# A change to a kernel

A Trainium2 kernel in raw Bass. Each change is traced through the code before it is run; then its result is given, and at the end why.

## The inputs

The reference program's inputs, by name, type and shape:

~~~text
x: float32 [4, 512, 512]
ctx_1024: float32 [4, 512, 256]
L0_xattn_in_proj_w: float32 [512, 256]
L0_xattn_conv_w: float32 [512, 1, 4]
L0_xattn_conv_b: float32 [512]
L0_xattn_x_proj_w: float32 [48, 512]
L0_xattn_dt_proj_w: float32 [512, 16]
L0_xattn_dt_proj_b: float32 [512]
L0_xattn_A_log: float32 [512, 16]
L0_xattn_D: float32 [512]
L0_ffn_gate_w: float32 [16, 512]
L0_ffn_sgate_w: float32 [1, 512]
L0_ffn_w13: float32 [16, 704, 512]
L0_ffn_w2: float32 [16, 512, 352]
L0_ffn_shared_gate_up_w: float32 [2816, 512]
L0_ffn_shared_down_w: float32 [512, 1408]
L1_xattn_in_proj_w: float32 [512, 256]
L1_xattn_conv_w: float32 [512, 4]
L1_xattn_conv_b: float32 [512]
L1_xattn_x_proj_w: float32 [48, 512]
L1_xattn_dt_proj_w: float32 [512, 16]
L1_xattn_dt_proj_b: float32 [512]
L1_xattn_A_log: float32 [512, 16]
L1_xattn_D: float32 [512]
L1_ffn_w_gate: float32 [2048, 512]
L1_ffn_w_up: float32 [2048, 512]
L1_ffn_w_down: float32 [512, 2048]
~~~

## The kernel

This version passes the check below. Parts that the changes do not touch are left out, as marked.

~~~python
import concourse.bass as bass
from concourse import mybir
from contextlib import ExitStack
F32 = mybir.dt.float32
F16 = mybir.dt.float16
BF16 = mybir.dt.bfloat16
I32 = mybir.dt.int32
U32 = mybir.dt.uint32
ALU = mybir.AluOpType
ACT = mybir.ActivationFunctionType
AX = mybir.AxisListType
ds = bass.ds
P = 128
B, L, H = 4, 512, 512
T = B * L
TT = T // P
DM = 256
DI, NS, DC, DR = 512, 16, 4, 16
KC = DI // P
HC = KC // 2
HK = H // P
E, TOPK, IE = 16, 4, 352
ISH = 1408
NSH = ISH // IE
NSTEP = T * TOPK // P + E
# ... lines 26 to 28 left out
WS = 256.0
# ... lines 30 to 33 left out
R = 4
# ... lines 35 to 38 left out
STEPS = 2 * NS
# ... lines 40 to 45 left out
    def sb(self, name, shape, dt=F32):
        return self.ctx.enter_context(self.nc.sbuf_tensor(f"{self.tag}_{name}", shape, dt))
    def ps(self, name, shape, dt=F32):
        return self.ctx.enter_context(self.nc.psum_tensor(f"{self.tag}_{name}", shape, dt))
    def sem(self, name):
        self.sems.append(self.ctx.enter_context(self.nc.semaphore(f"{self.tag}_{name}")))
        return self.sems[-1]
    def clear(self):
        with self.nc.Block() as block:
            @block.sync
            def _(sp):
                for s in self.sems:
                    sp.sem_clear(s)
# ... lines 59 to 67 stand in the diff
        self.cw = m.sb("cw", [P, KC, DC])
        self.cb = m.sb("cb", [P, KC])
        self.db = m.sb("db", [P, KC])
        self.alog = m.sb("alog", [P, KC, NS])
        self.A = m.sb("A", [P, KC, NS])
        self.Dv = m.sb("Dv", [P, KC])
        self.ident = m.sb("ident", [P, P])
        self.U = m.sb("U", [P, dbl, KC, L])
        self.dlt = m.sb("dlt", [P, dbl, KC, L])
        self.du = m.sb("du", [P, dbl, KC, L])
        self.bc3 = m.sb("bc3", [96, dbl, L], BF16)
        self.low = m.sb("low", [P, L])
        self.Cs = m.sb("Cs", [P, R, L])
        self.dA = m.sb("dA", [P, ring, HC, L])
# ... lines 82 to 87 stand in the diff
        else:
            self.acc = m.sb("acc", [P, KC, L])[:]
            self.tmp = m.sb("tmp", [P, KC, L])[:]
        self.bu = m.ps("bu", [P, HC, L])
        self.pB = m.ps("pB", [P, L])
        self.pC = m.ps("pC", [P, L]) if alone else self.pB
        self.pY = [m.ps(f"pY{k}", [P, L]) for k in range(HC)] if alone else None
        self.pw = [m.ps(f"pw{i}", [P, L]) for i in range(2)] if alone else [self.bu[:, k, :] for k in range(2)]
        self.loaded = m.sem("loaded")
        self.cx_in = m.sem("cx_in")
# ... lines 98 to 103 stand in the diff
        self.u_rdy = m.sem("u_rdy")
        self.xp_rdy = m.sem("xp_rdy")
        self.dts_rdy = m.sem("dts_rdy")
        self.bc_split = m.sem("bc_split")
        self.dtz_rdy = m.sem("dtz_rdy")
        self.ar_rdy = m.sem("ar_rdy")
# ... lines 110 to 113 left out
        self.d_step = m.sem("d_step")
# ... lines 115 to 125 left out
        self.y_dram = m.sem("y_dram")
    def load(self, sp):
        d, l = self.d, self.l
        for dst, src in [(self.ident[:], d["ident"]), (self.sel[:], d["sel"]),
                         (self.w_in[:], d[f"w_in{l}"].rearrange("(k p) n -> p k n", p=P)),
                         (self.w_x[:], d[f"w_x{l}"].rearrange("(k p) n -> p k n", p=P)),
                         (self.w_up[96:96 + DR, :], d[f"w_up{l}"]),
                         (self.cw[:], d[f"cw{l}"].rearrange("(k p) n -> p k n", p=P)),
# ... lines 134 to 143 stand in the diff
            sp.wait_ge(self.y_out, 2 * b + 2)
        else:
            sp.wait_ge(self.acc_done, (b + 1) * STEPS + R)
        sp.dma_start(y_ssm[b * L:(b + 1) * L, :].rearrange("(k p) n -> p k n", p=P),
                     self.U[:, b % self.dbl, :, :]).then_inc(self.y_dram, 16)
# ... lines 149 to 170 stand in the diff
        mm.then_inc(self.xp_rdy, 1)
    def pe_dt(self, pe, b, c):
        pe.wait_ge(self.dts_rdy, b + 1)
        if c == 1:
            pe.wait_ge(self.bc_split, 5 * (b + 1))
        if c >= 2:
            pe.wait_ge(self.ar_rdy, b * KC + c - 1)
        self.nc.tensor.matmul(self.pw[(c + 1) % 2][:], self.w_up[96:96 + DR, c * P:(c + 1) * P],
                              self.low[96:96 + DR, :], start=True, stop=True).then_inc(self.dtz_rdy, 1)
    def pe_spread_b(self, pe, b, s, n):
        pe.wait_ge(self.bu_done, s + 1)
        if not self.alone:
            pe.wait_ge(self.c_evac, s + 1)
        self.nc.tensor.matmul(self.pB[:], self.sel[:, ds(n, 1), :], self.bc3[:, b % self.dbl, :],
                              start=True, stop=True).then_inc(self.b_rdy, 1)
    def pe_spread_c(self, pe, b, s, n):
        if self.alone:
# ... lines 188 to 190 left out
        self.nc.tensor.matmul(self.pC[:], self.sel[:, ds(n + NS, 1), :], self.bc3[:, b % self.dbl, :],
                              start=True, stop=True).then_inc(self.c_rdy, 1)
    def pe_y_init(self, pe, b, half):
        if 2 * b + half > 0:
            pe.wait_ge(self.y_out, 2 * b + half)
        for k in range(HC):
            mm = self.nc.tensor.matmul(self.pY[k][:], self.diagD[:, half * HC + k, :],
                                       self.U[:, b % self.dbl, half * HC + k, :],
                                       start=True, stop=False, skip_group_check=True)
        mm.then_inc(self.y_init, 1)
    def pe_sum(self, pe, s, j, last=False):
        pe.wait_ge(self.prod_done, s + 1 + R)
        for k in range(HC):
            mm = self.nc.tensor.matmul(self.pY[k][:], self.ident[:], self.hs[:, j, k, :],
                                       start=False, stop=last, skip_group_check=True)
# ... lines 206 to 212 stand in the diff
        act.sem_inc(self.c_evac, 1)
        act.wait_ge(self.a_neg, 1)
        act.wait_ge(self.diag_rdy, KC + 1 if self.alone else 1)
    def act_conv(self, act, b, c):
        act.wait_ge(self.in_rdy, b * KC + c + 1)
        if b:
            act.wait_ge(self.d_step, 3 * b)
            if not self.alone:
# ... lines 221 to 226 stand in the diff
            act.wait_ge(self.y_dram, 16 * (b - self.dbl + 1))
        self.nc.scalar.activation(self.U[:, b % self.dbl, :, :], self.acc, ACT.Silu).then_inc(self.u_rdy, 1)
    def act_dt(self, act, b):
        act.wait_ge(self.xp_rdy, b + 1)
# ... lines 231 to 238 stand in the diff
    def act_e(self, act, b):
        act.wait_ge(self.ar_rdy, (b + 1) * KC)
        self.nc.scalar.activation(self.acc, self.acc, ACT.Exp, scale=-1.0).then_inc(self.e_rdy, 1)
    def act_ln(self, act, b):
        act.wait_ge(self.q_rdy, b + 1)
        self.nc.scalar.activation(self.tmp, self.tmp, ACT.Ln, bias=1.0).then_inc(self.ln_rdy, 1)
# ... lines 245 to 248 left out
    def act_exp(self, act, b, half, s, n, j):
        nc, q = self.nc, j % self.ring
        act.wait_ge(self.scan_done, s + 1)
        for k in range(HC):
            c = half * HC + k
            ex = nc.scalar.activation(self.dA[:, q, k, 1:L], self.dlt[:, b % self.dbl, c, 1:L], ACT.Exp,
                                      scale=self.A[:, c, ds(n, 1)])
        ex.then_inc(self.exp_rdy, 1)
    def act_y(self, act, b, half):
        act.wait_ge(self.sum_done, (2 * b + half + 1) * NS + R)
        for k in range(HC):
            cp = self.nc.scalar.copy(self.U[:, b % self.dbl, half * HC + k, :], self.pY[k][:])
# ... lines 261 to 267 stand in the diff
        nc.vector.memset(self.dA[:, :, :, 0:1], 0.0).then_inc(self.diag_rdy, 1)
        dve.sem_inc(self.bu_done, 1)
        dve.sem_inc(self.scan_done, self.ring)
    def dve_conv(self, dve, b, c):
        g, acc, cw = b * KC + c, self.acc, self.cw
        dve.wait_ge(self.conv_a, g + 1)
        for t in range(1, DC):
            if t > 1:
                dve.wait_ge(self.conv_v, 3 * g + t - 1)
            self.nc.vector.scalar_tensor_tensor(
                out=acc[:, c, t:L], in0=self.pw[c % 2][:, 0:L - t], scalar=cw[:, c, DC - 1 - t:DC - t],
                in1=acc[:, c, t:L], op0=ALU.mult, op1=ALU.add).then_inc(self.conv_v, 1)
    def dve_split(self, dve, b):
        V, q, part, rest, ps = self.nc.vector, 5 * b, self.bc3[:, b % self.dbl, :], self.low[64:96, :], self.pw[0]
# ... lines 282 to 284 left out
        V.tensor_tensor(rest, ps[64:96, :], part[64:96, :], ALU.subtract).then_inc(self.bc_split, 1)
        V.tensor_tensor(part[32:64, :], ps[32:64, :], part[32:64, :], ALU.subtract).then_inc(self.bc_split, 1)
# ... lines 287 to 289 left out
        V.tensor_tensor(part[64:96, :], rest, part[64:96, :], ALU.subtract).then_inc(self.bc_split, 1)
    def dve_t(self, dve, b):
# ... lines 292 to 295 left out
        V.tensor_tensor(self.acc, self.acc, self.tmp, ALU.subtract).then_inc(self.q_rdy, 1)
    def dve_delta(self, dve, b):
        V, D_ = self.nc.vector, self.dlt[:, b % self.dbl, :, :]
        dve.wait_ge(self.q_rdy, b + 1)
        V.tensor_tensor(D_, D_, self.acc, ALU.add).then_inc(self.d_step, 1)
        dve.wait_ge(self.d_step, 3 * b + 1)
        dve.wait_ge(self.ln_rdy, b + 1)
        V.tensor_tensor(D_, D_, self.tmp, ALU.add).then_inc(self.d_step, 1)
        dve.wait_ge(self.d_step, 3 * b + 2)
        V.tensor_tensor(self.du[:, b % self.dbl, :, :], D_, self.U[:, b % self.dbl, :, :], ALU.mult)\
         .then_inc(self.d_step, 1)
    def dve_step(self, dve, b, half, s, j):
# ... lines 308 to 310 left out
        nc.vector.tensor_tensor(self.bu[:], self.du[:, b % self.dbl, half * HC:(half + 1) * HC, :],
                                self.pB[:].unsqueeze(1).to_broadcast([P, HC, L]), ALU.mult).then_inc(self.bu_done, 1)
        if self.alone:
            dve.wait_ge(self.sum_done, s + 1)
        else:
            dve.wait_ge(self.acc_done, s + 1)
        dve.wait_ge(self.exp_rdy, s + 1)
        dve.wait_ge(self.bu_done, s + 2)
        nc.vector.tensor_tensor_scan(self.hs[:, j, :, :].rearrange("p k t -> p (k t)"),
                                     self.dA[:, q, :, :].rearrange("p k t -> p (k t)"),
                                     self.bu[:].rearrange("p k t -> p (k t)"),
# ... lines 322 to 327 stand in the diff
        U = self.U[:, b % self.dbl, :, :]
        pool.wait_ge(self.d_step, 3 * (b + 1))
        self.nc.gpsimd.tensor_tensor(U, U, self.Dv[:].unsqueeze(2).to_broadcast([P, KC, L]), ALU.mult)\
            .then_inc(self.y_init, 1)
        pool.wait_ge(self.y_init, b + 1)
    def pool_add(self, pool, b, half, s, j):
        Y = self.U[:, b % self.dbl, half * HC:(half + 1) * HC, :]
        pool.wait_ge(self.prod_done, s + 1 + R)
        pool.wait_ge(self.acc_done, s + R)
        self.nc.gpsimd.tensor_tensor(Y, Y, self.hs[:, j, :, :], ALU.add).then_inc(self.acc_done, 1)
    def pool_step(self, pool, s, j):
        pool.wait_ge(self.scan_done, s + 1 + self.ring)
        pool.wait_ge(self.c_evac, s + 2)
        self.nc.gpsimd.tensor_tensor(self.hs[:, j, :, :], self.hs[:, j, :, :],
                                     self.Cs[:, j:j + 1, :].to_broadcast([P, HC, L]), ALU.mult)\
            .then_inc(self.prod_done, 1)
def ssm_first(nc, d, X, y_ssm):
    with ExitStack() as ctx:
        m = Mem(nc, ctx, "ssm0")
        S = Ssm(nc, m, 0, d, dbl=2, ring=R, alone=True)
        NCH = 2 * B * STEPS // R
        CW = NEX * WE // NCH
        wst = m.sb("wst", [P, 2, CW])
        whi = m.sb("whi", [P, 2, CW], F16)
        wlo = m.sb("wlo", [P, 2, CW], F16)
# ... lines 353 to 358 stand in the diff
        LAG = R - 1
        with nc.Block() as block:
            @block.sync
            def _(sp):
                S.load(sp)
                S.load_ctx(sp, 0)
                def w_load(k, i):
                    sp.dma_start(wst[:, k, :], d["w_all"][:, ds(i * (2 * CW) + k * CW, CW)]).then_inc(w_in[k], 16)
                def w_store(k, i, n):
                    sp.wait_ge(lo_rdy, n)
                    sp.dma_start(d["w_hi"][:, ds(i * (2 * CW) + k * CW, CW)], whi[:, k, :]).then_inc(w_out[k], 16)
                    sp.dma_start(d["w_lo"][:, ds(i * (2 * CW) + k * CW, CW)], wlo[:, k, :]).then_inc(w_out[k], 16)
# ... lines 371 to 378 left out
                    w_store(k, NCH // 2 - 1, NCH - 1 + k)
                sp.wait_ge(x_in, 16)
                for k in range(2):
                    sp.wait_ge(w_out[k], 16 * NCH)
                sp.wait_ge(S.y_dram, 16 * B)
            @block.tensor
# ... lines 385 to 393 stand in the diff
                        for c in range(2):
                            S.pe_dt(pe, b, c + (2 if at == 11 else 0))
                def scan(b, half):
                    s0 = b * STEPS + half * NS
                    pe.wait_ge(S.bc_split, 5 * (b + 1))
                    for n in range(R):
                        S.pe_spread_b(pe, b, s0 + n, n)
                        S.pe_spread_c(pe, b, s0 + n, n)
                        if n == LAG:
                            S.pe_y_init(pe, b, half)
                        if b or half or n == LAG:
                            S.pe_sum(pe, s0 + n - LAG, (n - LAG) % R, last=(n == LAG - 1))
                        if b + 1 < B:
                            prologue(b + 1, n + R * half)
                    if half:
                        for n in range(R, NS):
                            S.pe_spread_b(pe, b, s0 + n, n)
                            S.pe_spread_c(pe, b, s0 + n, n)
                            S.pe_sum(pe, s0 + n - LAG, (n - LAG) % R)
                            if b + 1 < B:
                                prologue(b + 1, n + R)
                        return
                    with pe.Fori(1, NS // R) as i:
                        for j in range(R):
                            S.pe_spread_b(pe, b, R * i + (s0 + j), R * i + j)
                            S.pe_spread_c(pe, b, R * i + (s0 + j), R * i + j)
                            S.pe_sum(pe, R * i + (s0 + j - LAG), (j - LAG) % R)
# ... lines 421 to 423 left out
                for b in range(B):
                    scan(b, 0)
                    scan(b, 1)
                for n in range(LAG):
                    S.pe_sum(pe, B * STEPS - LAG + n, (n - LAG) % R, last=(n == LAG - 1))
            @block.scalar
            def _(act):
# ... lines 431 to 444 stand in the diff
                        S.act_e(act, b)
                    if at == 14:
                        S.act_ln(act, b)
                def hi(k, i):
                    act.wait_ge(w_in[k], 16 * i + 16)
# ... lines 450 to 455 stand in the diff
                    for n in range(R):
                        S.act_c(act, s0 + n, n)
                        S.act_exp(act, b, half, s0 + n, n, n)
                        if n == LAG - 1 and (b or half):
                            S.act_y(act, b - 1 + half, 1 - half)
                            if not half:
                                S.store_y(act, y_ssm, b - 1)
                        if n % 2 == 0:
                            hi(n // 2, s0 // R)
                        if b + 1 < B:
                            prologue(b + 1, n + R * half)
                    if half:
                        for n in range(R, NS):
                            S.act_c(act, s0 + n, n % R)
                            S.act_exp(act, b, half, s0 + n, n, n % R)
                            if n % 2 == 0:
                                hi(n % R // 2, (s0 + n) // R)
                            if b + 1 < B:
                                prologue(b + 1, n + R)
                        return
                    with act.Fori(1, NS // R) as i:
                        for j in range(R):
                            S.act_c(act, R * i + (s0 + j), j)
                            S.act_exp(act, b, half, R * i + (s0 + j), R * i + j, j)
                            if j % 2 == 0:
                                hi(j // 2, i + s0 // R)
                for at in range(AT):
                    prologue(0, at)
                for b in range(B):
                    scan(b, 0)
                    scan(b, 1)
                S.act_y(act, B - 1, 1)
                S.store_y(act, y_ssm, B - 1)
            @block.vector
# ... lines 490 to 532 stand in the diff
                    scan(b, 0)
                    scan(b, 1)
# ... lines 535 to 545 stand in the diff
        m = Mem(nc, ctx, f"gate{l}")
        ident = m.sb("ident", [P, P])
        Y = m.sb("Y", [P, TT, L])
        xT = m.sb("xT", [P, 4, HK, P])
        st = m.sb("st", [P, 2, TT, 6])
        mv = m.sb("mv", [P, TT, 2])
# ... lines 552 to 555 left out
        G = m.sb("G", [P, TT, L])
# ... lines 557 to 561 left out
        loaded = m.sem("loaded")
        y_in = [m.sem(f"y_in{i}") for i in range(B)]
# ... lines 564 to 579 left out
        with nc.Block() as block:
            @block.sync
            def _(sp):
                sp.dma_start(ident[:], d["ident"]).then_inc(loaded, 16)
                if l == 0:
                    sp.dma_start(wr[:], d["w_router"].rearrange("(k p) n -> p k n", p=P)).then_inc(loaded, 16)
# ... lines 586 to 592 left out
            def _(dve):
# ... lines 594 to 602 left out
                nc.vector.scalar_tensor_tensor(out=nmr[:, 0, :], in0=mv[:, :, 0], scalar=-1.0, in1=rstd[:, 0, :],
                                               op0=ALU.mult, op1=ALU.mult).then_inc(ln_rdy, 1)
# ... lines 605 to 618 left out
                def layernorm(b):
# ... lines 620 to 623 left out
                    nc.vector.scalar_tensor_tensor(out=nmr[:, 1, own], in0=r["mv"][:, own, 0], scalar=-1.0,
                                                   in1=rstd[:, 1, own], op0=ALU.mult, op1=ALU.mult).then_inc(ln_rdy, 1)
                    dve.wait_ge(ln_rdy, b + 2)
                    for c in range(KC):
# ... lines 628 to 631 left out
                        nc.vector.tensor_scalar(xn[:, i % 4, :], X[:, i, :], rstd[:, 1, i:i + 1], nmr[:, 1, i:i + 1],
                                                ALU.mult, ALU.add).then_inc(xn_rdy, 1)
                add(0)
                add(1)
                for b in range(B):
                    if l == 0:
                        layernorm(b)
                    if b + 2 < B:
                        add(b + 2)
            @block.scalar
            def _(act):
                for b in range(B):
# ... lines 644 to 647 left out
                nc.scalar.activation(sd[:, 0, :], mv[:, :, 1], ACT.Sqrt, bias=eps[:]).then_inc(sd_rdy, 1)
                act.wait_ge(ln_rdy, 1)
                for i in range(TT):
                    nc.scalar.activation(G[:, i, :], X[:, i, :], ACT.Silu, bias=nmr[:, 0, i:i + 1],
                                         scale=rstd[:, 0, i:i + 1]).then_inc(g_rdy, 1)
                def second(b):
                    own = slice(b * KC, (b + 1) * KC)
                    act.wait_ge(mv_rdy, TT + (b + 1) * KC)
                    nc.scalar.activation(sd[:, 1, own], r["mv"][:, own, 1], ACT.Sqrt, bias=eps[:]).then_inc(sd_rdy, 1)
# ... lines 657 to 663 left out
                if l == 0:
                    second(0)
                    second(1)
                    for b in range(B):
                        evac(b)
                        if b + 2 < B:
# ... lines 670 to 673 left out
            def _(pool):
                for i in range(TT):
                    pool.wait_ge(y_in[i // KC], 16)
                    pool.wait_ge(g_rdy, i + 1)
                    nc.gpsimd.tensor_tensor(Y[:, i, :], Y[:, i, :], G[:, i, :], ALU.mult).then_inc(yg_rdy, 1)
            @block.tensor
            def _(pe):
                pe.wait_ge(loaded, NLOAD)
# ... lines 682 to 690 left out
                def router(b):
# ... lines 692 to 699 left out
                    for t in range(KC):
                        i = b * KC + t
                        pe.wait_ge(xT_rdy, i + 1)
                        for k in range(HK):
                            mm = nc.tensor.matmul(plog[:, i, 0:E + 1], xT[:, i % 4, k, :], wr[:, k, :],
                                                  start=(k == 0), stop=(k == HK - 1))
                        mm.then_inc(lg_rdy, 1)
                y_transpose(0)
                y_transpose(1)
                for b in range(B):
                    if b + 2 < B:
# ... lines 711 to 714 left out
def routing(nc, d, r):
    with ExitStack() as ctx:
# ... lines 717 to 753 left out
        loaded = m.sem("loaded")
# ... lines 755 to 762 left out
        with nc.Block() as block:
            @block.sync
            def _(sp):
                for dst, n in [(tri, "tri"), (ones, "ones"), (e_of, "e_of"), (thr, "thr"), (col, "col"), (tok, "tok")]:
                    sp.dma_start(dst[:], d[n]).then_inc(loaded, 16)
                sp.dma_start(turn[:], d["turn"]).then_inc(loaded, 16)
                sp.dma_start(r["first"][:], d["first"]).then_inc(loaded, 16)
                sp.dma_start(r["tab"][:], d["tab"]).then_inc(loaded, 16)
# ... lines 771 to 776 left out
            def _(dve):
# ... lines 778 to 784 left out
                dve.wait_ge(loaded, 144)
                own(V.reduce_max(mx[:], logit, AX.X))
                V.tensor_tensor(ex[:], logit, mx[:].unsqueeze(2).to_broadcast([P, TT, E]), ALU.subtract).then_inc(mx_rdy, 1)
# ... lines 788 to 790 left out
                own(V.tensor_tensor(ex[:], ex[:], ri[:].unsqueeze(2).to_broadcast([P, TT, E]), ALU.mult))
# ... lines 792 to 798 left out
                for k in range(TOPK):
                    q = V.tensor_tensor(oh[:, k, :, :], e_of[:].unsqueeze(1).to_broadcast([P, TT, E]),
                                        idf[:, :, k:k + 1].to_broadcast([P, TT, E]), ALU.is_equal)
# ... lines 802 to 811 left out
                own(V.tensor_tensor(cmp[:], off[:, TT, :].unsqueeze(2).to_broadcast([P, E, TT]),
                                    thr[:].unsqueeze(1).to_broadcast([P, E, TT]), ALU.is_gt))
                own(V.reduce_sum(nt[:], cmp[:], AX.X))
                own(V.tensor_scalar(nt[:], nt[:], 1.0, None, ALU.max))
                own(V.tensor_tensor_scan(incl[:], one_e[:], nt[:], 0.0, ALU.mult, ALU.add))
                own(V.tensor_tensor(start[:], incl[:], nt[:], ALU.subtract))
                own(V.scalar_tensor_tensor(out=base[:], in0=start[:].unsqueeze(1).to_broadcast([P, TT, E]), scalar=float(P),
                                           in1=off[:, 0:TT, :], op0=ALU.mult, op1=ALU.add))
                own(V.tensor_tensor(base[:], base[:], pr_[:].rearrange("p (t e) -> p t e", e=E), ALU.add))
                for k in range(TOPK):
                    q = V.tensor_tensor(oh[:, k, :, :], oh[:, k, :, :], base[:], ALU.mult)
# ... lines 823 to 832 left out
                for g in range(TT * TOPK):
# ... lines 834 to 837 left out
                    V.tensor_scalar(ohs[:, g % 4, :], col[:, 0:NSTEP], stf[:, i, k:k + 1], tok[:, i:i + 1],
                                    ALU.is_equal, ALU.mult).then_inc(oh_rdy, 1)
                own(V.tensor_tensor(scm[:], start[0:1, :].unsqueeze(1).to_broadcast([1, NSTEP, E]),
                                    col[0:1, 0:NSTEP].unsqueeze(2).to_broadcast([1, NSTEP, E]), ALU.is_le))
# ... lines 842 to 844 left out
                own(V.tensor_tensor(scm[:], scm[:], turn[:].unsqueeze(1).to_broadcast([1, NSTEP, E]), ALU.mult))
# ... lines 846 to 852 left out
            def _(pe):
                pe.wait_ge(loaded, 144)
# ... lines 855 to 863 left out
def experts_and_ssm(nc, d, r, X, y_ssm):
    with ExitStack() as ctx:
        m = Mem(nc, ctx, "moe")
        S = Ssm(nc, m, 1, d, dbl=1, ring=2, alone=False)
# ... lines 868 to 884 left out
        py = m.ps("py", [P, H])
        w_in = m.sem("w_in")
# ... lines 887 to 905 left out
        PRO = 4
        PER = PRO + STEPS
        assert B * PER == NALL
        def halves(eng, one, b, h):
            g0, s0 = b * PER + PRO + h * NS, b * STEPS + h * NS
            change = g0 + R - 2 < NA <= g0 + NS - 3
            for n in range(NS if change else R):
                one(h, g0 + n, (g0 + n) // 2, s0 + n, (s0 + n) // 2, n, n % R, g0 + n - 2 >= NA)
            if change:
                return
            with eng.Fori(1, NS // R) as i:
                for j in range(R):
                    one(h, R * i + (g0 + j), (R // 2) * i + (g0 + j) // 2, R * i + (s0 + j),
                        (R // 2) * i + (s0 + j) // 2, R * i + j, j, g0 + R - 2 >= NA)
        with nc.Block() as block:
            @block.sync
            def _(sp):
                S.load(sp)
                S.load_ctx(sp, 0)
                for n in range(NEX):
# ... lines 926 to 932 left out
                    for W, src in ((Wh, d["w_hi"]), (Wl, d["w_lo"])):
                        sp.dma_start(W[:, n % WR, :], src[:, e * WE:(e + 1) * WE]).then_inc(w_in, 16)
                    sp.wait_ge(w_in, 32 * (n + 1))
                    sp.sem_inc(w_rdy, 1)
                sp.wait_ge(S.y_dram, 16 * B)
            @block.gpsimd
            def _(pool):
# ... lines 940 to 952 left out
                for b in range(B):
                    def one(half, g, g2, s, p, n, j, routed):
                        if not isinstance(g, int) or g + 2 < NALL:
                            ahead(g, j % 2)
                        if isinstance(n, int) and s == b * STEPS:
                            S.pool_y_init(pool, b)
                        if not (isinstance(n, int) and s == b * STEPS):
                            last = 0 if isinstance(n, int) and n == 0 else half
# ... lines 961 to 972 left out
            def _(pe):
# ... lines 974 to 984 left out
                def down(g):
# ... lines 986 to 989 left out
                    for q, (_, n) in enumerate(ICH):
                        for z, (ht, W) in enumerate(((hth, Wh), (hth, Wl), (htl, Wh))):
                            mm = nc.tensor.matmul(py[:], ht[0:n, q, :], w_of(W, w, n, o + q * H, H),
                                                  start=(q == 0 and z == 0), stop=(q == 2 and z == 2))
                    mm.then_inc(y_rdy, 1)
# ... lines 995 to 1001 left out
                def up(g):
# ... lines 1003 to 1006 left out
                    for k in range(HK):
                        for xt, W, z in ((xth, Wh, 0), (xth, Wl, 1), (xtl, Wh, 2)):
                            for ps, o in ((pg, 0), (pu, IE)):
                                mm = nc.tensor.matmul(ps[:], xt[:, k, :], w_of(W, w, P, k * 2 * IE + o, IE),
                                                      start=(k == 0 and z == 0), stop=(k == HK - 1 and z == 2))
                    mm.then_inc(gu_rdy, 1)
# ... lines 1013 to 1054 left out
            def _(act):
                def x_hi(g):
                    act.wait_ge(tx_rdy, g + 1)
                    nc.scalar.activation(xth[:], px[:], ACT.Copy, scale=XS).then_inc(xh_rdy, 1)
# ... lines 1059 to 1062 left out
                def tanh(g):
                    act.wait_ge(gu_rdy, g + 1)
                    nc.scalar.activation(sg[:], pg[:], ACT.Tanh, scale=0.5 / (XS * WS)).then_inc(sg_rdy, 1)
# ... lines 1066 to 1075 left out
                for b in range(B):
# ... lines 1077 to 1102 left out
                    def one(h, g, g2, s, p, n, j, routed):
                        x_hi(g)
                        if isinstance(n, int) and s == b * STEPS:
                            act.wait_ge(S.d_step, 3 * (b + 1))
# ... lines 1107 to 1118 left out
            def _(dve):
                def x_lo(g):
                    dve.wait_ge(xh_rdy, g + 1)
                    nc.vector.scalar_tensor_tensor(out=xtl[:], in0=px[:], scalar=XS, in1=xth[:],
                                                   op0=ALU.mult, op1=ALU.subtract).then_inc(xl_rdy, 1)
# ... lines 1124 to 1128 left out
                def silu_up(g):
                    dve.wait_ge(sg_rdy, g + 1)
                    nc.vector.scalar_tensor_tensor(out=sg[:], in0=sg[:], scalar=1.0, in1=pg[:],
                                                   op0=ALU.add, op1=ALU.mult).then_inc(gt_rdy, 1)
                    dve.wait_ge(gt_rdy, g + 1)
                    nc.vector.scalar_tensor_tensor(out=hh[:], in0=pu[:], scalar=0.5 * HS / (XS * WS) ** 2, in1=sg[:],
                                                   op0=ALU.mult, op1=ALU.mult).then_inc(hh_rdy, 1)
                def y(g, g2, j, routed):
# ... lines 1137 to 1139 left out
                    if routed:
                        if not isinstance(g, int) or g >= NA + 2:
                            dve.wait_ge(y_st[j], 16 * g2 - 16 * (NA // 2))
                        nc.vector.tensor_scalar(yo[:, j, :], py[:], 1.0 / (HS * WS), None, ALU.mult).then_inc(py_read, 1)
# ... lines 1144 to 1147 left out
                    nc.vector.scalar_tensor_tensor(out=xs, in0=py[:], scalar=sigs[:, ds(t, 1)], in1=xs,
                                                   op0=ALU.mult, op1=ALU.add).then_inc(py_read, 1)
                def y_before(g, g2, j, routed):
                    if not isinstance(g, int) or g >= 2:
                        y(g - 2, g2 - 1, j, routed)
                nc.vector.tensor_scalar(sigs[:], r["sig"][:], 1.0 / (HS * WS), None, ALU.mult).then_inc(sg_scl, 1)
                S.dve_start(dve)
                dve.wait_ge(sg_scl, 1)
                for b in range(B):
                    for at in range(PRO):
# ... lines 1158 to 1160 left out
                        if at == 0:
                            S.dve_conv(dve, b, 0)
                            S.dve_conv(dve, b, 1)
                        if at == 1:
                            S.dve_conv(dve, b, 2)
                            S.dve_conv(dve, b, 3)
# ... lines 1167 to 1174 left out
                    def one(half, g, g2, s, p, n, j, routed):
                        x_lo(g)
                        if isinstance(n, int) and s == b * STEPS:
                            dve.wait_ge(S.d_step, 3 * (b + 1))
# ... lines 1179 to 1190 left out
def combine(nc, d, r, X, Wq, wsc):
    with ExitStack() as ctx:
        m = Mem(nc, ctx, "comb")
        NR = 8
        NP = 3 * 4
        yr = m.sb("yr", [P, NR, H])
        W = m.sb("W", [P, NP, IF])
# ... lines 1198 to 1205 left out
        w_in = [m.sem(f"w_in{i}") for i in range(NP)]
# ... lines 1207 to 1217 left out
        with nc.Block() as block:
            @block.sync
            def _(sp):
                sp.dma_start(ones[:], d["ones"]).then_inc(ones_in, 16)
                for n in range(NP):
                    dst = W[:, n, :] if n < 8 else W[:, n, :].rearrange("p (k n) -> p k n", k=4)
                    sp.dma_start(dst, src[n]).then_inc(w_in[n], 16)
# ... lines 1225 to 1239 left out
            def _(act):
                def up(n):
                    nc.scalar.activation(W[:, n, :], W[:, n, :], ACT.Identity, bias=rnd[:, 0:1],
                                         scale=inv[:, n // 4:n // 4 + 1]).then_inc(up_rdy, 1)
# ... lines 1244 to 1246 left out
                for n in range(NP):
# ... lines 1248 to 1250 left out
                    nc.scalar.activation(Wq[n // 4][:, n % 4, :], W[:, n, :], ACT.Identity,
                                         bias=rnd[:, 1:2]).then_inc(wq_rdy, 1)
            @block.vector
            def _(dve):
# ... lines 1255 to 1257 left out
                def magnitude(n):
                    dve.wait_ge(w_in[n], 16)
# ... lines 1260 to 1264 left out
                def scales():
                    dve.wait_ge(all_rdy, 1)
                    V.tensor_scalar(wsc[:], pa[:, 0:3], 1.0 / (H * IF), EPS, ALU.mult, ALU.add).then_inc(sc_rdy, 1)
# ... lines 1268 to 1272 left out
                for g in range(TT * TOPK):
# ... lines 1274 to 1277 left out
                    V.scalar_tensor_tensor(out=X[:, i, :], in0=yr[:, g % NR, :], scalar=r["w8"][:, i, k:k + 1],
                                           in1=X[:, i, :], op0=ALU.mult, op1=ALU.add).then_inc(used, 1)
# ... lines 1280 to 1288 left out
def quant_ffn(nc, d, r, X, Wq, wsc, out):
    with ExitStack() as ctx:
# ... lines 1291 to 1311 left out
        loaded = m.sem("loaded")
# ... lines 1313 to 1335 left out
        with nc.Block() as block:
            @block.sync
            def _(sp):
                sp.dma_start(ident[:], d["ident_bf"]).then_inc(loaded, 16)
# ... lines 1340 to 1344 left out
            def _(dve):
# ... lines 1346 to 1355 left out
                V.scalar_tensor_tensor(out=nmr[:], in0=mv[:, :, 0], scalar=-1.0, in1=rstd[:], op0=ALU.mult,
                                       op1=ALU.mult).then_inc(ln_rdy, 1)
                def x_scale(i):
# ... lines 1359 to 1361 left out
                    own(V.tensor_scalar(s[:, 1:2], s[:, 0:1], 1.0 / 127.0, EPS, ALU.mult, ALU.add))
                    V.tensor_scalar(s[:, 3:4], s[:, 1:2], wsc[:, 0:1], None, ALU.mult)
                    V.tensor_scalar(s[:, 4:5], s[:, 1:2], wsc[:, 1:2], None, ALU.mult)
                    V.reciprocal(s[:, 2:3], s[:, 1:2]).then_inc(xs_rdy, 1)
                def add(i):
                    dve.wait_ge(dn_rdy, i + 1)
                    V.scalar_tensor_tensor(out=X[:, i, :], in0=pd[:], scalar=sh[:, i, 3:4], in1=X[:, i, :],
                                           op0=ALU.mult, op1=ALU.add).then_inc(x_rdy, 1)
                x_scale(0)
                x_scale(1)
                for i in range(TT):
                    dve.wait_ge(xs_rdy, i + 1)
                    for f in range(FC):
                        g, own_f = i * FC + f, gg[:, i % 2, f * 512:(f + 1) * 512]
                        dve.wait_ge(sg_rdy, g + 1)
                        V.scalar_tensor_tensor(out=own_f, in0=pu[g % 2][:], scalar=sx[:, i, 4:5], in1=own_f,
                                               op0=ALU.mult, op1=ALU.mult).then_inc(gh_rdy, 1)
# ... lines 1379 to 1384 left out
                    own(V.tensor_scalar(s[:, 1:2], s[:, 0:1], 1.0 / 127.0, EPS, ALU.mult, ALU.add))
                    V.tensor_scalar(s[:, 3:4], s[:, 1:2], wsc[:, 2:3], None, ALU.mult)
# ... lines 1387 to 1400 left out
            def _(act):
                act.wait_ge(eps_rdy, 1)
                nc.scalar.activation(sd[:], mv[:, :, 1], ACT.Sqrt, bias=eps[:]).then_inc(sd_rdy, 1)
                act.wait_ge(ln_rdy, 1)
                def layernorm(i):
                    if i >= 2:
                        act.wait_ge(xq_rdy, i - 1)
                    nc.scalar.activation(xn[:, i % 2, :], X[:, i, :], ACT.Identity, bias=nmr[:, i:i + 1],
                                         scale=rstd[:, i:i + 1]).then_inc(xn_rdy, 1)
                def x_round(i):
# ... lines 1411 to 1413 left out
                    nc.scalar.activation(xi, xi, ACT.Identity, bias=rnd[:], scale=sx[:, i, 2:3]).then_inc(xr_rdy, 1)
# ... lines 1415 to 1425 left out
                for i in range(TT):
                    for f in range(FC):
# ... lines 1428 to 1431 left out
                        nc.scalar.activation(gg[:, i % 2, f * 512:(f + 1) * 512], pg[g % 2][:], ACT.Silu,
                                             scale=sx[:, i, 3:4]).then_inc(sg_rdy, 1)
# ... lines 1434 to 1442 left out
                    for a in range(2):
                        half = gg[:, i % 2, a * IF // 2:(a + 1) * IF // 2]
                        nc.scalar.activation(half, half, ACT.Identity, bias=rnd[:], scale=sh[:, i, 2:3]).then_inc(rnd_rdy, 1)
# ... lines 1446 to 1456 left out
            def _(pe):
                pe.wait_ge(loaded, 16)
# ... lines 1459 to 1475 left out
                def down(i):
                    if i:
                        pe.wait_ge(x_rdy, i)
                    for k in range(FK):
                        if k % 8 == 0:
                            pe.wait_ge(hqT_rdy, 2 * i + k // 8 + 1)
                        mm = nc.tensor.matmul(pd[:], hqT[:, i % 2, k, :], Wq[2][:, k // 4, (k % 4) * H:(k % 4 + 1) * H],
                                              start=(k == 0), stop=(k == FK - 1))
                    mm.then_inc(dn_rdy, 1)
                x_transpose(0)
                for i in range(TT):
                    pe.wait_ge(xqT_rdy, i + 1)
                    for f in range(FC):
# ... lines 1489 to 1491 left out
                        for ps, w in ((pg, 0), (pu, 1)):
                            for k in range(HK):
                                mm = nc.tensor.matmul(ps[g % 2][:], xqT[:, i % 2, k, :], Wq[w][:, k, f * 512:(f + 1) * 512],
                                                      start=(k == 0), stop=(k == HK - 1))
                        mm.then_inc(gu_rdy, 1)
# ... lines 1497 to 1505 left out
def bass_program(nc, d, out):
# ... lines 1507 to 1509 left out
    y_ssm = nc.dram_tensor("y_ssm", (T, L), F32).ap()
    with ExitStack() as ctx:
# ... lines 1512 to 1514 left out
        r = {
            "xn_d": nc.dram_tensor("xn_d", (T, H), F32).ap(),
# ... lines 1517 to 1534 left out
def layouts(inputs):
# ... lines 1536 to 1539 left out
    d = {
        "x": c(a["x"].reshape(T, H)),
        "ctxT": c(a["ctx_1024"].reshape(T, DM).T),
# ... lines 1543 to 1546 left out
    d.update({
# ... lines 1548 to 1556 left out
        "tab": np.array([[g // TT + 1, g // TT % WR, g % TT] if g < NA else [0] * 3
                         for g in range(NALL)], np.int32).T.copy()[None],
        "w_router": c(np.concatenate([a["L0_ffn_gate_w"], a["L0_ffn_sgate_w"]], 0).T),
        "w_all": w_all(a),
        "w_gate": c(a["L1_ffn_w_gate"].T),
        "w_up": c(a["L1_ffn_w_up"].T),
        "w_down": c(a["L1_ffn_w_down"].T),
    })
    for l in range(2):
        w = {k[len(f"L{l}_xattn_"):]: v for k, v in a.items() if k.startswith(f"L{l}_xattn_")}
        xp = w["x_proj_w"]
        d[f"w_in{l}"] = c(w["in_proj_w"].T)
# ... lines 1569 to 1574 stand in the diff
        d[f"alog{l}"] = c(w["A_log"])
    return d
def w_all(a):
    import numpy as np
    w13 = [*a["L0_ffn_w13"], *a["L0_ffn_shared_gate_up_w"].reshape(2, NSH, IE, H).transpose(1, 0, 2, 3)]
    w2 = [*a["L0_ffn_w2"], *a["L0_ffn_shared_down_w"].reshape(H, NSH, IE).transpose(1, 0, 2)]
    w = np.zeros((P, NEX, 2 * IE * HK + 3 * H), np.float32)
    for e in range(NEX):
        up = w13[e].reshape(2 * IE, HK, P).transpose(2, 1, 0)
        w[:, e, :HK * 2 * IE] = up.reshape(P, HK * 2 * IE)
        down = np.zeros((3 * P, H), np.float32)
        down[:IE] = w2[e].T
        w[:, e, HK * 2 * IE:] = down.reshape(3, P, H).transpose(1, 0, 2).reshape(P, 3 * H)
    return w.reshape(P, NEX * WE)
def kernel(**inputs):
# ... lines 1590 to 1596 left out
    out = nc.dram_tensor("out_0_dram", (T, H), F32, kind="ExternalOutput").ap()
    bass_program(nc, aps, out)
    r = run_bass_kernel_spmd(nc, [arrays], core_ids=[0])
    return r.results[0]["out_0_dram"].reshape(B, L, H)
~~~

## The check

Each version is built for the chip and then run in the instruction-level simulator with its race detector on. The run must end, and the outputs must be finite and agree with the reference within bounds. A version can fail by a data race, a semaphore race, a deadlock, NaN or inf, wrong values, a read of memory that it has not written, or a refusal by the build. The simulator fills memory that was never written with NaN and refuses most reads of bytes that still belong to an earlier tile.

## Change 1, to the kernel above

~~~diff
--- before.py
+++ after.py
@@ -59,9 +59,11 @@
 class Ssm:
     def __init__(self, nc, m, l, d, dbl, ring, alone):
         self.alone = alone
+        self.nload = 176 if alone else 160
+        self.nu = KC if alone else 1
         self.nc, self.l, self.d, self.dbl, self.ring = nc, l, d, dbl, ring
         self.sel = m.sb("sel", [96, 2 * NS, P], BF16)
-        self.cx = m.sb("cx", [P, 2, L])
+        self.cx = m.sb("cx", [P, 2, DC - 1 + L])
         self.w_in = m.sb("w_in", [P, 2, DI])
         self.w_x = m.sb("w_x", [P, KC, 96 + DR])
         self.w_up = m.sb("w_up", [P, DI])
@@ -82,6 +84,8 @@
         self.hs = m.sb("hs", [P, R, HC, L])
         if alone:
             self.diagD = m.sb("diagD", [P, KC, P])
+            self.w4 = m.sb("w4", [P, 2, DC, DI])
+            self.cwb = self.hs[:, 0:2, :, :].rearrange("p a b t -> p (a b) t")
         if not alone:
             self.acc = self.hs[:, 0:2, :, :].rearrange("p a b t -> p (a b) t")
             self.tmp = self.hs[:, 2:4, :, :].rearrange("p a b t -> p (a b) t")
@@ -98,6 +102,8 @@
         self.a_exp = m.sem("a_exp")
         self.a_neg = m.sem("a_neg")
         self.diag_rdy = m.sem("diag_rdy")
+        self.w4_rdy = m.sem("w4_rdy")
+        self.cx_pad = m.sem("cx_pad")
         self.in_rdy = m.sem("in_rdy")
         self.conv_a = m.sem("conv_a")
         self.conv_v = m.sem("conv_v")
@@ -134,10 +140,12 @@
                          (self.cb[:], d[f"cb{l}"]), (self.db[:], d[f"db{l}"]), (self.Dv[:], d[f"D{l}"]),
                          (self.alog[:], d[f"alog{l}"].rearrange("(k p) n -> p k n", p=P))]:
             sp.dma_start(dst, src).then_inc(self.loaded, 16)
+        if self.alone:
+            sp.dma_start(self.cwb, d[f"cwt{l}"].unsqueeze(0).to_broadcast([P, DC, DI])).then_inc(self.loaded, 16)
     def load_ctx(self, sp, b):
         if b:
             sp.wait_ge(self.in_rdy, KC * b)
-        sp.dma_start(self.cx[:], self.d["ctxT"].rearrange("(k p) n -> p k n", p=P)[:, :, b * L:(b + 1) * L])\
+        sp.dma_start(self.cx[:, :, DC - 1:], self.d["ctxT"].rearrange("(k p) n -> p k n", p=P)[:, :, b * L:(b + 1) * L])\
           .then_inc(self.cx_in, 16)
     def store_y(self, sp, y_ssm, b):
         if self.alone:
@@ -149,22 +157,30 @@
     def pe_start(self, pe):
         if self.alone:
             pe.sem_inc(self.sum_done, R)
-        pe.wait_ge(self.loaded, 160)
+            pe.wait_ge(self.cx_pad, 1)
+            pe.wait_ge(self.w4_rdy, 2)
+        pe.wait_ge(self.loaded, self.nload)
     def pe_in(self, pe, b, c):
         nc, g = self.nc, b * KC + c
         pe.wait_ge(self.cx_in, 16 * (b + 1))
         if c >= 2:
-            pe.wait_ge(self.conv_v, 3 * (g - 1))
+            pe.wait_ge(self.u_rdy, g - 1) if self.alone else pe.wait_ge(self.conv_v, 3 * (g - 1))
         elif b:
             pe.wait_ge(self.ar_rdy, b * KC)
             if not self.alone:
                 pe.wait_ge(self.scan_done, b * STEPS + self.ring)
-        for k in range(2):
-            mm = nc.tensor.matmul(self.pw[c % 2][:], self.w_in[:, k, c * P:(c + 1) * P], self.cx[:, k, :],
-                                  start=(k == 0), stop=(k == 1))
+        if self.alone:
+            for k in range(2):
+                for t in range(DC):
+                    mm = nc.tensor.matmul(self.pw[c % 2][:], self.w4[:, k, t, c * P:(c + 1) * P], self.cx[:, k, t:t + L],
+                                          start=(k == 0 and t == 0), stop=(k == 1 and t == DC - 1))
+        else:
+            for k in range(2):
+                mm = nc.tensor.matmul(self.pw[c % 2][:], self.w_in[:, k, c * P:(c + 1) * P], self.cx[:, k, DC - 1:],
+                                      start=(k == 0), stop=(k == 1))
         mm.then_inc(self.in_rdy, 1)
     def pe_x(self, pe, b):
-        pe.wait_ge(self.u_rdy, b + 1)
+        pe.wait_ge(self.u_rdy, (b + 1) * self.nu)
         for c in range(KC):
             mm = self.nc.tensor.matmul(self.pw[0][0:96 + DR, :], self.w_x[:, c, :], self.U[:, b % self.dbl, c, :],
                                        start=(c == 0), stop=(c == KC - 1))
@@ -206,7 +222,7 @@
         mm.then_inc(self.sum_done, 1)
     def act_start(self, act):
         nc = self.nc
-        act.wait_ge(self.loaded, 160)
+        act.wait_ge(self.loaded, self.nload)
         nc.scalar.activation(self.alog[:], self.alog[:], ACT.Exp).then_inc(self.a_exp, 1)
         act.wait_ge(self.a_exp, 1)
         nc.scalar.activation(self.A[:], self.alog[:], ACT.Copy, scale=-1.0).then_inc(self.a_neg, 1)
@@ -221,6 +237,12 @@
                 act.wait_ge(self.acc_done, b * STEPS + R)
         self.nc.scalar.activation(self.acc[:, c, :], self.pw[c % 2][:], ACT.Identity,
                                   bias=self.cb[:, c:c + 1], scale=self.cw[:, c, DC - 1:DC]).then_inc(self.conv_a, 1)
+    def act_u_chunk(self, act, b, c):
+        act.wait_ge(self.in_rdy, b * KC + c + 1)
+        if b >= self.dbl:
+            act.wait_ge(self.y_dram, 16 * (b - self.dbl + 1))
+        self.nc.scalar.activation(self.U[:, b % self.dbl, c, :], self.pw[c % 2][:], ACT.Silu,
+                                  bias=self.cb[:, c:c + 1]).then_inc(self.u_rdy, 1)
     def act_u(self, act, b):
         act.wait_ge(self.conv_v, 3 * KC * (b + 1))
         if b >= self.dbl:
@@ -231,8 +253,10 @@
         self.nc.scalar.copy(self.low[96:96 + DR, :], self.pw[0][96:96 + DR, :]).then_inc(self.dts_rdy, 1)
     def act_z(self, act, b, c):
         nc = self.nc
-        act.wait_ge(self.u_rdy, b + 1)
+        act.wait_ge(self.u_rdy, (b + 1) * self.nu)
         act.wait_ge(self.dtz_rdy, b * KC + c + 1)
+        if b and self.alone:
+            act.wait_ge(self.d_step, 3 * b)
         nc.scalar.activation(self.acc[:, c, :], self.pw[(c + 1) % 2][:], ACT.Abs, bias=self.db[:, c:c + 1])
         nc.scalar.activation(self.dlt[:, b % self.dbl, c, :], self.pw[(c + 1) % 2][:], ACT.Relu,
                              bias=self.db[:, c:c + 1]).then_inc(self.ar_rdy, 1)
@@ -261,7 +285,10 @@
         cp.then_inc(self.y_out, 1)
     def dve_start(self, dve):
         nc = self.nc
-        dve.wait_ge(self.loaded, 160)
+        dve.wait_ge(self.loaded, self.nload)
+        if self.alone:
+            nc.vector.tensor_tensor(self.w4[:, 0, :, :], self.w_in[:, 0:1, :].to_broadcast([P, DC, DI]), self.cwb,
+                                    ALU.mult).then_inc(self.w4_rdy, 1)
         for c in range(KC if self.alone else 0):
             nc.vector.tensor_scalar(self.diagD[:, c, :], self.ident[:], self.Dv[:, c:c + 1], None,
                                     ALU.mult).then_inc(self.diag_rdy, 1)
@@ -322,6 +349,11 @@
                                      0.0, ALU.mult, ALU.add).then_inc(self.scan_done, 1)
     def pool_start(self, pool):
         pool.sem_inc(self.prod_done, R)
+        if self.alone:
+            self.nc.gpsimd.memset(self.cx[:, :, 0:DC - 1], 0.0).then_inc(self.cx_pad, 1)
+            pool.wait_ge(self.loaded, self.nload)
+            self.nc.gpsimd.tensor_tensor(self.w4[:, 1, :, :], self.w_in[:, 1:2, :].to_broadcast([P, DC, DI]), self.cwb,
+                                         ALU.mult).then_inc(self.w4_rdy, 1)
         if not self.alone:
             pool.sem_inc(self.acc_done, R)
     def pool_y_init(self, pool, b):
@@ -353,6 +385,7 @@
         x_in = m.sem("x_in")
         w_in = [m.sem(f"w_in{i}") for i in range(2)]
         hi_rdy = m.sem("hi_rdy")
+        ws_rdy = m.sem("ws_rdy")
         lo_rdy = m.sem("lo_rdy")
         w_out = [m.sem(f"w_out{i}") for i in range(2)]
         AT = 16
@@ -385,9 +418,9 @@
             def _(pe):
                 S.pe_start(pe)
                 def prologue(b, at):
-                    if at == 0 or at == 3:
+                    if at == 2 or at == 4:
                         for c in range(2):
-                            S.pe_in(pe, b, c + (2 if at else 0))
+                            S.pe_in(pe, b, c + (2 if at == 4 else 0))
                     if at == 7:
                         S.pe_x(pe, b)
                     if at == 9 or at == 11:
@@ -431,14 +464,12 @@
                 S.act_start(act)
                 def prologue(b, at):
                     for c in range(2):
-                        if at == 1 or at == 4:
-                            S.act_conv(act, b, c + (2 if at == 4 else 0))
-                        if at == 4 and c == 1 and b + 1 < B:
+                        if at == 3 or at == 5:
+                            S.act_u_chunk(act, b, c + (2 if at == 5 else 0))
+                        if at == 5 and c == 1 and b + 1 < B:
                             S.load_ctx(act, b + 1)
                         if at == 10 or at == 12:
                             S.act_z(act, b, c + (2 if at == 12 else 0))
-                    if at == 6:
-                        S.act_u(act, b)
                     if at == 8:
                         S.act_dt(act, b)
                     if at == 12:
@@ -450,6 +481,8 @@
                     if not isinstance(i, int) or i:
                         act.wait_ge(w_out[k], 32 * i)
                     nc.scalar.activation(whi[:, k, :], wst[:, k, :], ACT.Copy, scale=WS).then_inc(hi_rdy, 1)
+                    act.wait_ge(hi_rdy, 2 * i + (k + 1))
+                    nc.scalar.activation(wst[:, k, :], wst[:, k, :], ACT.Copy, scale=WS).then_inc(ws_rdy, 1)
                 def scan(b, half):
                     s0 = b * STEPS + half * NS
                     act.wait_ge(S.d_step, 3 * (b + 1))
@@ -490,43 +523,28 @@
             def _(dve):
                 S.dve_start(dve)
                 def prologue(b, at):
-                    if at == 2 or at == 5:
-                        for c in range(2):
-                            S.dve_conv(dve, b, c + (2 if at == 5 else 0))
                     if at == 8:
                         S.dve_split(dve, b)
                     if at == 13:
                         S.dve_t(dve, b)
                     if at == 15:
                         S.dve_delta(dve, b)
-                def lo(k, i):
-                    dve.wait_ge(hi_rdy, 2 * i + (k + 1))
-                    if not isinstance(i, int) or i:
-                        dve.wait_ge(w_out[k], 32 * i)
-                    nc.vector.scalar_tensor_tensor(out=wlo[:, k, :], in0=wst[:, k, :], scalar=WS, in1=whi[:, k, :],
-                                                   op0=ALU.mult, op1=ALU.subtract).then_inc(lo_rdy, 1)
                 def scan(b, half):
                     s0 = b * STEPS + half * NS
                     dve.wait_ge(S.d_step, 3 * (b + 1))
                     for n in range(R):
                         S.dve_step(dve, b, half, s0 + n, n)
-                        if n % 2:
-                            lo(n // 2, s0 // R)
                         if b + 1 < B:
                             prologue(b + 1, n + R * half)
                     if half:
                         for n in range(R, NS):
                             S.dve_step(dve, b, half, s0 + n, n % R)
-                            if n % 2:
-                                lo(n % R // 2, (s0 + n) // R)
                             if b + 1 < B:
                                 prologue(b + 1, n + R)
                         return
                     with dve.Fori(1, NS // R) as i:
                         for j in range(R):
                             S.dve_step(dve, b, half, R * i + (s0 + j), j)
-                            if j % 2:
-                                lo(j // 2, i + s0 // R)
                 for at in range(AT):
                     prologue(0, at)
                 for b in range(B):
@@ -535,11 +553,20 @@
             @block.gpsimd
             def _(pool):
                 S.pool_start(pool)
+                def lo(k, i):
+                    pool.wait_ge(ws_rdy, 2 * i + (k + 1))
+                    if not isinstance(i, int) or i:
+                        pool.wait_ge(w_out[k], 32 * i)
+                    nc.gpsimd.tensor_tensor(wlo[:, k, :], wst[:, k, :], whi[:, k, :], ALU.subtract).then_inc(lo_rdy, 1)
                 for n in range(R):
                     S.pool_step(pool, n, n)
+                    if n % 2:
+                        lo(n // 2, 0)
                 with pool.Fori(1, B * STEPS // R) as i:
                     for j in range(R):
                         S.pool_step(pool, R * i + j, j)
+                        if j % 2:
+                            lo(j // 2, i)
         m.clear()
 def gate(nc, l, d, X, y_ssm, r):
     with ExitStack() as ctx:
@@ -1569,6 +1596,7 @@
         d[f"w_x{l}"] = c(np.concatenate([xp[DR:]] * 3 + [xp[:DR]], 0).T)
         d[f"w_up{l}"] = c(w["dt_proj_w"].T)
         d[f"cw{l}"] = c(w["conv_w"].reshape(DI, DC))
+        d[f"cwt{l}"] = c(w["conv_w"].reshape(DI, DC).T)
         d[f"cb{l}"] = c(w["conv_b"].reshape(KC, P).T)
         d[f"db{l}"] = c(w["dt_proj_b"].reshape(KC, P).T)
         d[f"D{l}"] = c(w["D"].reshape(KC, P).T)
~~~

### Trace

1. Inventory of the hunks.
 - `Ssm.__init__`: `nload`, `nu`; `cx` becomes [P,2,515].
 - `alone` only: new `w4` [P,2,4,512]; `cwb` is a view of `hs[:,0:2]`.
 - New semaphores `w4_rdy`, `cx_pad`.
 - `load`, `load_ctx`: broadcast DMA of `cwt` into `cwb`; `cx` filled from column 3.
 - `pe_start`, `pe_in`, `pe_x`: new waits, eight matmuls per chunk into `pw[c % 2]`.
 - `act_start`, `act_u_chunk`, `act_z`: SiLU straight from PSUM; new `d_step` wait.
 - `dve_start`, `pool_start`: one half of `w4` each; pad memset.
 - `ssm_first`: PE input at 2 and 4, Act chunks at 3 and 5, DVE conv removed; `hi` gains an in-place scaling with `ws_rdy`; `lo` moves to gpsimd.
 - `layouts`: `cwt{l}`.

2. Load count. The list has ident, sel, w_in, w_x, w_up, cw, cb, db, Dv, alog: ten, 160. The extra DMA gives 176 when `alone`, and `nload` agrees on PE, Act, DVE and Pool. With `alone=False` it stays 160. `cwt` is [4,512]; `cwb` is [P,2·2,512]. Shapes agree.

3. Space. Per partition in `Ssm`, in bytes: sel 8192, cx 4120, w_in 4096, w_x 1792, w_up 2048, small tensors with ident 1136, U, dlt and du 49152, bc3 2048, low 2048, Cs 8192, dA 16384, hs 16384, diagD 2048, w4 16384, acc and tmp 16384: 150408. NCH = 64; taking NEX = 20 and WE = 4352 from the `w_all` shapes, CW = 1360, and wst, whi, wlo take 10880+5440+5440 = 21760, giving 172168. X as [P,16,512] fp32 would add 32768: 204936 against about 212992. About 7,900 bytes remain for whatever else `bass_program` may hold then; those allocations are left out. The visible names (`w8`, `mv`, `sig`, `first`, `tab`) look like small tables. The total cannot be formed fully, so this stays a residual risk. PSUM is bu 2 + pB + pC + pY 2 + pw 2 = 8 banks, unchanged.

4. Can the scan overwrite `cwb` while Pool reads it? Scan 0 writes `hs[:,0]`. DVE's own read of `cwb` is covered, like Pool's, by its `w4_rdy` increment. For both reads, PE executes `pe.wait_ge(self.w4_rdy, 2)` before its first matmul. Only two increments exist, one from DVE and one from Pool, so 2 means both are complete. DVE's first `bu` product needs `pB`, filled by PE after that, and `dve_delta` needs Act results derived from PE. Scan 0 waits `bu_done`. The alias is released before reuse, and the DMA fill was waited by both readers.

5. `cx` pad. Pool memsets columns 0:3 and the DMA writes 3:515; bytes are disjoint. PE waits `cx_pad` 1 and `cx_in`. Later loads never touch the pad, so zeros persist across batches. In the `alone=False` path PE reads only `DC - 1:`, so the unwritten pad is never read there.

6. Arithmetic. For output column l, tap t reads `cx[l+t]` = x[l+t-3], weighted by w_in[n]·cw[n,t]. The old code used tap 3 unshifted and tap 3−t shifted by t: the same sum. `start` only at k=0,t=0; `stop` at k=1,t=3; N=512 is one bank. `cb` enters as the SiLU bias, formerly as the Identity bias. Values agree up to rounding.

7. `pw` reuse. Chunk g=2 waits `u_rdy` ≥ 1, g=3 waits ≥ 2; at b=1, g=6 waits 5 and g=7 waits 6. Each is the chunk that last read that bank. c<2 at b≥1 waits `ar_rdy` 4b, all `act_z` reads. The `dve_split` reads of `pw[0]` are covered by `bc_split` in `pe_dt` c=1. `pe_x` waits 4(b+1), all four SiLUs. Closed.

8. Removed conv waits: `act_conv` held `d_step` 3b before writing `acc`. Now `act_z` is the first writer of `acc`, and it carries `act.wait_ge(self.d_step, 3 * b)`. b=1 needs 3, the complete first `dve_delta`, which read `acc` and `tmp`. All four `acc` chunks are written by Abs before Exp reads them, so nothing unwritten is read.

9. U reuse, moved from at=6 to at=3: could Act wait for a store it has not issued? Prologue b+1=2 runs in scan(1): at=3 is n=3, needing `y_dram` ≥ 16. `store_y(act, y_ssm, 0)` is issued at n = LAG−1 = 2, before it. For b+1=3, 32 is needed and store 1 was issued at n=2 of scan(2). `act_y` before the store waited for the sums, which follow PE's `y_init` reads. The store completes without Act. No cycle and no overwrite.

10. Stage order. half 0 runs at=0..3, half 1 runs at=4..19. PE puts chunks 0,1 at at=2; Act reads them at at=3; PE's at=4 needs only those. Act's at=5 follows, then `load_ctx` waits `in_rdy` 4(b+1). PE's `y_init` at n=3 waits for `act_y` at Act's n=2, ahead of the new chunk wait. No circular dependence.

11. `hi` and `lo`. i=0: `hi(0)` gives `hi_rdy` 1, waits 1, scales `wst`, `ws_rdy` 1; `hi(1)` reaches 2. i=5: waits 11 and 12. i=31: 63 and 64. Pool waits the same numbers on `ws_rdy`; its loop covers i=1..31 after the unrolled 0. In-place scaling follows the completed `whi` read, so no hazard inside Act. `wlo` = 256·w − whi, where scaling by 256 is a power of two, as before. Pool operands are all SBUF, which satisfies the Trainium skill's PSUM page on GpSimd.

12. Could this chain stall? Pool's `lo(0,i)` follows step 4i+1 and needs Act's step 4i. Act's `hi(0,i)` at step 4i needs stores of i−1, enabled by Pool at step 4i−3; `hi(1,i)` at 4i+2 needs Pool at 4i−1. Act's ring of four exps does not require Pool to be further ahead. `w_store` waits `lo_rdy`, which now implies hi and scaling are complete. The refill of `wst` sits in left-out lines 371 to 378; its old second reader was `lo`, so its release must already rest on `lo_rdy`, and that still covers all users.

13. Hunk for `layouts`: `cwt` is [4,512] made contiguous; `cwt1` is built but unread. The names are passed through `arrays`, in left-out lines.

14. Weighing. No fault found in ordering, counts or values. The riskiest new access is the `cwb` alias of `hs`, closed by `pe.wait_ge(self.w4_rdy, 2)`. The remaining doubt is the SBUF margin of about 8 KB with hidden residents. The forecast is a pass.

Verdict before the run: it passes the check (chance of passing: 83 in 100).

### Result

The version passed the check.

## Why change 1 passed

A near version deadlocked:

~~~text
DeadlockException: Deadlock detected!
simulate(): machine quiescent with 24 timeline(s) still parked — deadlock:
  Core 0: ACT waits for an instruction of its own.
  The program has branches, so an instruction said to be still to come may never run.
  Core 0: ACT is stuck at I-1739 (Activation, kernel.py:244): ssm0_y_dram (Sem132) is 0 and must be >= 16. ACT I-1753 (DMACopy, kernel.py:155) would add 16, but comes 10 instructions after this wait, on the same engine; 3 more instructions would add to it.
[cut]
~~~

From that version to this one:

~~~diff
--- before.py
+++ after.py
@@ -419,7 +419,7 @@
                 S.pe_start(pe)
                 def prologue(b, at):
-                    if at == 0 or at == 3:
+                    if at == 2 or at == 4:
                         for c in range(2):
-                            S.pe_in(pe, b, c + (2 if at else 0))
+                            S.pe_in(pe, b, c + (2 if at == 4 else 0))
                     if at == 7:
                         S.pe_x(pe, b)
@@ -465,7 +465,7 @@
                 def prologue(b, at):
                     for c in range(2):
-                        if at == 1 or at == 4:
-                            S.act_u_chunk(act, b, c + (2 if at == 4 else 0))
-                        if at == 4 and c == 1 and b + 1 < B:
+                        if at == 3 or at == 5:
+                            S.act_u_chunk(act, b, c + (2 if at == 5 else 0))
+                        if at == 5 and c == 1 and b + 1 < B:
                             S.load_ctx(act, b + 1)
                         if at == 10 or at == 12:
~~~

The easiest place to break is the reuse of `U` with `dbl` = 2. `act_u_chunk` for b = 2 writes `U[:, 0, c, :]` and first waits `y_dram` ≥ 16, the completion of the batch 0 store. Act itself issues that store: `S.store_y(act, y_ssm, b - 1)` stands in scan(1, 0) under `n == LAG - 1`, so at n = 2. In that half `prologue(b + 1, n + R * half)` runs with at = n, after the store at the same n.

In the passing version the first chunks sit at `at == 3`, so they follow the store in Act's program. For b = 3 the wait is 32, and the batch 1 store again precedes it at n = 2 of scan(2, 0).

The near version placed them at `at == 1`. Its message shows this exactly: Act I-1739 (Activation) needs `ssm0_y_dram` ≥ 16 while it is 0, and the DMACopy I-1753 that would add 16 comes 10 instructions later on the same engine. The rule comes from the message and the code: an engine cannot wait on an increment that only a later instruction of its own program produces. The PE hunk moves the feeding matmuls to 2 and 4. It is not what the message blames, and no run of a version with only the Act move is shown.

On a chip. No chip run of this version is shown, and a pass in the simulator leaves that open.

The trace in hindsight. Step 9 decided it: it asked whether Act could wait for a store not yet issued, and placed the store at n = 2 and the chunk at n = 3, with 16 and 32 as the waits. Step 14 names the `cwb` alias of `hs` as the riskiest new access. That alias is closed, but the near run shows the store order to be the tighter place. Step 3 left an SBUF doubt of about 7,900 bytes because allocations in `bass_program` are left out; the successful build settles that they fit. Step 12 rested on left-out lines for the refill of `wst`, and step 13 for the passing of `cwt`; the pass bears out both in the simulator.

To carry over. When a stage that waits for a DMA completion is moved earlier in the program of the engine that also issues that DMA, place both in the unrolled order for the first batch whose wait applies, and check that the issue comes first.
